# A change to a kernel

A Trainium2 kernel in raw Bass. Each change is traced through the code before it is run; then its result is given, and at the end why.

## The inputs

From the reference program:

~~~python
kernel_name = 'mk_decoder_preln_d1_seqx_r4_ac97d9'
~~~

The reference program's inputs, by name, type and shape:

~~~text
x: float32 [4, 512, 256]
ctx_1024: float32 [4, 512, 256]
mask_Bx1xSxS2_if1: int32 [4, 1, 512, 512]
L0_attn_ln_scale: float32 [256]
L0_attn_ln_bias: float32 [256]
L0_attn_w_qkv: float32 [256, 768]
L0_attn_w_proj: float32 [256, 256]
L0_attn_b_proj: float32 [256]
L0_xattn_Wq: float32 [256, 256]
L0_xattn_bq: float32 [256]
L0_xattn_Wk: float32 [256, 256]
L0_xattn_bk: float32 [256]
L0_xattn_Wv: float32 [256, 256]
L0_xattn_bv: float32 [256]
L0_xattn_Wo: float32 [256, 256]
L0_xattn_bo: float32 [256]
L0_ffn_gate_W: float32 [256, 8]
L0_ffn_mlp_W1: float32 [4, 256, 1024]
L0_ffn_mlp_b1: float32 [4, 1024]
L0_ffn_mlp_W2: float32 [4, 1024, 256]
L0_ffn_mlp_b2: float32 [4, 256]
L0_ffn_kan_ln_g0: float32 [4, 256]
L0_ffn_kan_ln_b0: float32 [4, 256]
L0_ffn_kan_sl_W0: float32 [4, 2048, 512]
L0_ffn_kan_sl_b0: float32 [4, 512]
L0_ffn_kan_ln_g1: float32 [4, 512]
L0_ffn_kan_ln_b1: float32 [4, 512]
L0_ffn_kan_sl_W1: float32 [4, 4096, 256]
L0_ffn_kan_sl_b1: float32 [4, 256]
~~~

## The kernel

This version passes the check below. Parts that the changes do not touch are left out, as marked.

~~~python
from contextlib import ExitStack
import numpy as np
import concourse.bass as bass
from concourse import mybir
F32 = mybir.dt.float32
F32R = mybir.dt.float32r
BF16 = mybir.dt.bfloat16
I32 = mybir.dt.int32
U32 = mybir.dt.uint32
ALU = mybir.AluOpType
ACT = mybir.ActivationFunctionType
AX_X = mybir.AxisListType.X
P = 128
B, S, D = 4, 512, 256
TT = S // P
NT = B * TT
KC = D // P
H, HD = 16, 16
HP = H // 2
HG = H // 4
GP = HP // HG
PAD = 32
EPS = 1e-5
MASKED = -2.0 ** 60
SCORE_SCALE = 1.0 / float(np.sqrt(HD))
# ... lines 26 to 36 left out
def inverse_deviation(settled, moments, variance, inverse, guess, bits):
# ... lines 38 to 40 left out
    settled(dve.tensor_scalar(inverse.bitcast(I32), bits.bitcast(I32), -1.0, float(0x5F3759DF), ALU.mult, ALU.add))
    for _ in range(3):
        settled(dve.tensor_tensor(guess, inverse, inverse, ALU.mult))
        settled(dve.tensor_tensor(guess, guess, variance, ALU.mult))
        settled(dve.tensor_scalar(guess, guess, -0.5, 1.5, ALU.mult, ALU.add))
        settled(dve.tensor_tensor(inverse, inverse, guess, ALU.mult))
def attention(nc, cross, X, psum, const, dram, load_constants=None, prepare_constants=None, store=None):
# ... lines 48 to 58 left out
    def items(g, first=False, last=False):
        units = [([], []) for _ in range(UNITS)]
        def put(u, *item, late=False):
            units[u][late].append(item)
        ahead, group = divmod(g + 2, HG)
        if not (last and ahead):
            for i, (at_k, at_q) in enumerate(((2, 3), (5, 6)) if g == 2 else ((0, 1), (2, 5))):
# ... lines 66 to 73 stand in the diff
            if cross:
                put(2, "MT", 0, TT - 1, late=True)
            put(6, "OUT", -1, 0)
            put(7, "OUT", -1, 1, late=True)
        if g == 1 and not last:
            if cross:
                put(1, "T", 1, 0, late=True)
                put(4, "T", 1, 1, late=True)
            put(5, "T", 1, SRC * KC - 2, late=True)
            put(6, "T", 1, SRC * KC - 1)
        if g == 2 and not last:
            put(0, "K", 1, 0)
            put(1, "Q", 1, 0)
            put(4, "V", 1, 0, late=True)
            put(5, "V", 1, 1, late=True)
        if g == 3 and not last:
            put(6, "K", 1, 1)
            put(7, "Q", 1, 1, late=True)
            if cross:
                for t in range(TT - 1):
                    put(2 * t + 2, "MT", 1, t, late=True)
        return units
    prologue = [("T", 0, i) for i in range(SRC * KC)]
    for c in range(KC):
        prologue += [("K", 0, c), ("Q", 0, c)]
        prologue += [(kind, 0, GP * c + i) for i in range(GP) for kind in ("KD", "QD")]
    SCORES_FROM = prologue.index(("QD", 0, GP - 1)) + 1
    prologue += [("V", 0, i) for i in range(2)]
    if cross:
# ... lines 103 to 109 stand in the diff
    SPLIT_OF = {("T", i): i for i in range(SRC * KC)}
    SPLIT_OF.update({(kind, c): SRC * KC + 2 * c + i for c in range(KC) for i, kind in enumerate(("K", "Q"))})
    with ExitStack() as ctx:
        def sb(name, shape, dt=F32):
            return ctx.enter_context(nc.sbuf_tensor(f"{k}_{name}", shape, dt))
        def sem(name):
# ... lines 116 to 123 left out
        full = sb("full", [P, 2, S])
        source_h, source_l = sb("source_h", [P, SRC, KC, S], F32R), sb("source_l", [P, SRC, KC, S], F32R)
        base_h, base_l = sb("base_h", [P, KC, 2, S], F32R), sb("base_l", [P, KC, 2, S], F32R)
        KT, V, max_cols = const["KT"], const["V"], const["max_cols"]
        QT = sb("QT", [P, HP, S], F32R)
        V_next = Z
# ... lines 130 to 136 stand in the diff
        if cross:
            bias_scaled = sem("bias_scaled")
        else:
            x_in, x_rest_in, cleared, marked = sem("x_in"), sem("x_rest_in"), sem("cleared"), sem("marked")
        new_stats = sem("new_stats")
# ... lines 142 to 146 left out
        scoresT_ready, probs_ready, inverted = sem("scoresT_ready"), sem("probs_ready"), sem("inverted")
        av_ready, o_out, norm_step = sem("av_ready"), sem("o_out"), sem("norm_step")
        if cross:
            CTX = sb("CTX", [P, TT, D])
            mask = sb("mask", [P, TT, S], I32)
            mask_bias, mask_biasT = sb("mask_bias", [P, TT, S], BF16), sb("mask_biasT", [P, TT, S], BF16)
# ... lines 153 to 164 left out
        def applied(dve, i, dst, src, b, t):
# ... lines 166 to 171 left out
            return dve.tensor_scalar(dst, src, mean, inv, ALU.subtract, ALU.mult)
# ... lines 173 to 196 left out
        def load(sp):
            def one(dst, src, loaded):
                with nc.allow_non_contiguous_dma(reason="the biases and gains, once"):
                    sp.dma_start(dst, src).then_inc(loaded, 16)
# ... lines 201 to 220 left out
        def normalise_first(dve):
# ... lines 222 to 232 left out
            if cross:
                dve.wait_ge(small_in, SMALL)
                dve.tensor_scalar(bias_kq[:, :, 1], bias_kq[:, :, 1], SCORE_SCALE, None, ALU.mult).then_inc(bias_scaled, 1)
# ... lines 236 to 242 left out
        def mark_keys(act):
            act.wait_ge(const_in, 48)
            for j in range(4):
                rows = KT[96:P, :, :].rearrange("p (g j) s -> p g j s", j=4)[:, :, j, :]
                act.copy(rows, const["select_max"][96:P, j:j + 1].unsqueeze(2).to_broadcast([32, HG, S])
# ... lines 248 to 252 left out
        def clear(pool):
            for n, (at, value) in enumerate(((max_cols[:].bitcast(F32), 0.0), (V[:], 0.0),
                                             (V[:, :, :, HD:HD + 1], 1.0))):
# ... lines 256 to 270 left out
        def next_item(at):
            return at[0], at[1] + 1
# ... lines 273 to 276 left out
        def wait_read(eng, at):
            eng.wait_ge(item_read[at[1] % 2], at[0] * (IN_ROUND // 2) + at[1] // 2 + 1)
        with nc.Block() as block:
# ... lines 280 to 301 left out
            def _(pool):
                def add_residual(b):
                    tiles = bias_out[:].unsqueeze(1).to_broadcast([P, TT, D])
# ... lines 305 to 323 left out
                def place_values(b, g):
                    at = V_next[:].rearrange("p t (h d) -> p t h d", h=H)
                    pool.sem_inc(const["pool_waited"], 1)
                    pool.tensor_copy(V[:, :, 4 * g:4 * g + 4, 0:HD], at[:, :, 4 * g:4 * g + 4, :]).then_inc(v_placed, 1)
                def convert_mask(b, t):
                    pool.sem_inc(const["pool_waited"], 1)
                    pool.tensor_scalar(mask_bias[:, t, :], mask[:, t, :], 0.0, MASKED,
                                       ALU.is_equal, ALU.mult).then_inc(mask_ready, 1)
                def split_weighted(b, g, n):
                    at = b * (2 * HG) + 2 * g + 2
                    o = OT[:, g % 2, :]
                    wait_read(pool, n)
                    pool.sem_inc(const["pool_waited"], 1)
                    pool.tensor_scalar(OT_h[:, g, :], o, 1.0, 0.0, ALU.mult, ALU.add).then_inc(norm_step, 1)
                    pool.wait_ge(norm_step, at + 1)
                    pool.tensor_tensor(OT_l[:, g, :], o, OT_h[:, g, :].bitcast(F32), ALU.subtract).then_inc(norm_step, 1)
                def prepare():
                    pool.sem_inc(norm_step, 2)
# ... lines 342 to 346 left out
                    for i, item in enumerate(prologue):
# ... lines 348 to 363 left out
                        if item == ("V", 0, 0):
                            pool.wait_ge(small_in, SMALL)
                            add_residual(0)
                        if item == ("V", 0, 1):
# ... lines 368 to 370 left out
                def step(b, g, n, first, last):
                    for u, (early, late) in enumerate(items(g, first, last)):
# ... lines 373 to 378 left out
                            add_residual(b + 1)
                        if u == 5 and g == 3 and not last:
                            for v in range(3):
                                pool.wait_ge(av_ready, b * NT + 4 * v + 4)
                                place_values(b + 1, v)
                        if u == 5 and g == 0 and not first:
# ... lines 385 to 391 stand in the diff
                            n = next_item(n)
                        if not cross and u in SPLIT_AT:
                            split.cut(pool, b, len(SPLIT_AT) * g + SPLIT_AT.index(u))
                n = sections(pool, prepare, step)
                split_weighted(B - 1, HG - 1, next_item(n))
                pool.wait_ge(norm_step, 2 * HG * B + 2)
            @block.tensor
            def _(pe):
                ident, ident_b, ident_r = const["ident"], const["ident_b"], const["ident_r"]
                def item_products(item, b, n):
                    kind, ahead, i = item
                    b = b + ahead
                    out = bank_of(n)
                    if n[1] >= 2:
                        wait_read(pe, (n[0], n[1] - 2))
                    if kind == "T":
# ... lines 408 to 412 left out
                        for t in range(TT):
                            ins = pe.transpose(out[:, t * P:(t + 1) * P], what[:, t, c * P:(c + 1) * P], ident)
                    elif kind in ("K", "Q"):
# ... lines 416 to 424 left out
                    elif kind == "V":
# ... lines 426 to 436 left out
                    elif kind in ("KD", "QD"):
                        c, which = i // 4, "KQ".index(kind[0])
                        pe.wait_ge(low_ready, b * SPLITS + SPLIT_OF[kind[0], c] + 1)
                        for part, x in enumerate((base_h, base_l)):
                            ins = pe.matmul(out, const["select"][:, i % 4, which, part, :], x[:, c, which, :],
                                            start=(part == 0), stop=(part == 1))
                    elif kind == "MT":
                        pe.wait_ge(mask_ready, b * TT + TT)
                        for t in range(TT):
                            ins = pe.transpose(out[:, 0:S // 2].bitcast(BF16)[:, t * P:(t + 1) * P],
                                               mask_bias[:, t, i * P:(i + 1) * P], ident_b)
                    elif kind == "M":
                        pe.wait_ge(max_split, b * HG + i + 1)
# ... lines 450 to 466 stand in the diff
                            at = slice(t * P, (t + 1) * P)
                            terms = [(OT_h[:, g, at], w[:, g, :]) for g in range(HG) for w in (wo_h, wo_l)]
                            terms += [(OT_l[:, g, at], wo_h[:, g, :]) for g in range(HG)]
                            for j, (lhsT, rhs) in enumerate(terms):
                                ins = pe.matmul(out[:, (t % 2) * D:(t % 2 + 1) * D], lhsT, rhs,
# ... lines 472 to 480 left out
                def scores_transposed(b, g, u, i):
# ... lines 482 to 485 left out
                    elif c == 0 and not (isinstance(b, int) and b == 0):
# ... lines 487 to 490 left out
                    if cross:
                        ins = pe.matmul(out_c, ident_b, mask_biasT[:, t, :], start=False, stop=True)
                    ins.then_inc(scoresT_ready, 1)
                def weighted_values(b, g, t):
# ... lines 495 to 499 left out
                    for j in range(4):
                        ins = pe.matmul(psum[PAD * j:PAD * j + PAD, O_BANK, :], V[:, t, 4 * g + j, :],
                                        probsT[:, t % 2, j, :], start=(t == 0), stop=(t == TT - 1),
                                        tile_position=(0, PAD * j))
                    ins.then_inc(av_ready, 1)
                def prepare():
# ... lines 506 to 508 left out
                    for i, item in enumerate(prologue[:-1]):
# ... lines 510 to 514 left out
                        if i == SCORES_FROM:
                            for back in (1, 2):
                                wait_read(pe, (0, i - back))
# ... lines 518 to 523 left out
                def step(b, g, n, first, last):
                    ahead, group = divmod(g + 1, HG)
                    after = 0 if g == 1 or first else len(items((g - 1) % HG, last=last)[-1][1])
                    for back in (1, 2):
                        wait_read(pe, (n[0], n[1] - after - back))
                    s = 0
                    for u, (early, late) in enumerate(items(g, first, last)):
# ... lines 531 to 538 left out
                        for item in early:
                            item_products(item, b, n)
                            n = next_item(n)
# ... lines 542 to 548 left out
                        for item in late:
                            item_products(item, b, n)
                            n = next_item(n)
                n = sections(pe, prepare, step)
                weighted_values(B - 1, HG - 1, TT - 1)
                for item in END:
                    item_products(item, B - 1, n)
                    n = next_item(n)
            @block.scalar
            def _(act):
                def read_item(item, b, n):
# ... lines 560 to 564 left out
                    src = bank_of(n)
                    if kind in ("T", "K", "Q"):
# ... lines 567 to 573 left out
                        for out in (full[:, s % 2, :], hi):
                            if kind == "T" and cross:
                                ins = act.activation(out, src, ACT.Copy)
                            elif kind == "T":
                                ins = act.activation(out, src, ACT.Identity, bias=ln_affine[:, 1, i:i + 1],
                                                     scale=ln_affine[:, 0, i:i + 1])
                            else:
                                scale = SCORE_SCALE if kind == "Q" else 1.0
                                if cross:
                                    bias = bias_kq[:, i, "KQ".index(kind):"KQ".index(kind) + 1]
                                    ins = act.activation(out, src, ACT.Identity, bias=bias, scale=scale)
                                else:
                                    ins = act.activation(out, src, ACT.Copy, scale=scale)
                    elif kind == "KD":
                        for j in range(2):
                            ins = act.activation(KT[0:96, 2 * i + j, :], src[0:96], ACT.Copy,
                                                 scale=const["keep_head"][0:96, j:j + 1])
                    elif kind == "QD":
                        ins = act.copy(QT[:, i, :], src)
                    elif kind == "M":
                        ins = act.copy(QT[96:P, GP * i:GP * i + GP, :],
                                       src[96:P].unsqueeze(1).to_broadcast([32, GP, S]))
# ... lines 596 to 605 left out
                def take_weighted(b, g):
                    act.wait_ge(av_ready, b * NT + TT * g + TT)
                    if not (isinstance(b, int) and b == 0 and g < 2):
                        act.wait_ge(norm_step, b * (2 * HG) + 2 * g)
                    act.copy(OT[:, g % 2, :], psum[:, O_BANK, :]).then_inc(o_out, 1)
# ... lines 611 to 625 left out
                def step(b, g, n, first, last):
                    for u, (early, late) in enumerate(items(g, first, last)):
                        for item in early:
                            read_item(item, b, n)
                            n = next_item(n)
# ... lines 631 to 633 left out
                        for item in late:
                            read_item(item, b, n)
                            n = next_item(n)
                sections(act, prepare, step)
                take_weighted(B - 1, HG - 1)
            @block.vector
            def _(dve):
# ... lines 641 to 647 stand in the diff
                    two = src.rearrange("p (t e) -> p t e", t=2)
                    if kind == "V":
                        if not (isinstance(b, int) and b == 0):
                            dve.wait_ge(v_placed, b * HG)
                        out = V_next[:, 2 * i:2 * i + 2, :]
                        if cross:
                            ins = dve.tensor_tensor(out, two, bias_v[:].unsqueeze(1).to_broadcast([P, 2, D]), ALU.add)
                        else:
# ... lines 656 to 668 stand in the diff
                        ins = dve.tensor_tensor(Xi, two, Xi, ALU.add)
                    ins.then_inc(item_read[n[1] % 2], 1)
                    if kind == "OUT":
                        wait_read(dve, n)
                        dve.sem_inc(const["vector_waited"], 1)
# ... lines 674 to 676 left out
                def layer_norm_tile(b, k, steps):
# ... lines 678 to 684 left out
                    src = tile_of(X, b, t) if i == 0 else X1[:, t, :]
                    dst = Z[:, t, :] if i == LN - 1 else X1[:, t, :]
                    ins = applied(dve, i, dst, src, b, t)
# ... lines 688 to 710 left out
                def prepare():
                    normalise_first(dve)
                    if not cross:
                        dve.wait_ge(x_rest_in, 16)
                        scratch = OT[:].rearrange("p i (t d) -> p (i t) d", d=D)
# ... lines 716 to 720 left out
                def step(b, g, n, first, last):
# ... lines 722 to 725 left out
                    for u, (early, late) in enumerate(items(g, first, last)):
# ... lines 727 to 733 left out
                        for item in early + late:
                            read_item(item, b, n)
                            n = next_item(n)
                n = sections(dve, prepare, step)
                for item in END:
                    read_item(item, B - 1, n)
                    n = next_item(n)
# ... lines 741 to 746 left out
G = 8
GRID = np.linspace(-1.2, 0.2, G).astype(np.float32)
# ... lines 749 to 751 left out
GROUPS = (2 * B * S + E * (GS - 1)) // GS
REGION = B * S
# ... lines 754 to 765 left out
def experts(nc, X, psum, const, dram, store):
# ... lines 767 to 786 left out
            def sb(name, shape, dt=F32):
                return before.enter_context(nc.sbuf_tensor(name, shape, dt))
# ... lines 789 to 806 left out
def make_router(nc, ctx, X, psum, const, dram, share, hT_h, hT_l, rows):
    STEPS = (3 * TT + 15) + TT - 2 + 2 + 2 * TT + 4 + 2 + 1
    def sb(name, shape, dt=F32):
        return ctx.enter_context(nc.sbuf_tensor(f"r_{name}", shape, dt))
# ... lines 811 to 817 left out
    hT = sb("hT", [P, KC, S])
# ... lines 819 to 838 left out
    def tensor(pe, b):
        ident = const["ident"]
        def h_transposes():
# ... lines 842 to 844 left out
            for c in range(KC):
                for t in range(TT):
                    ins = pe.transpose(pair[:, c, t * P:(t + 1) * P], Hn[:, t, c * P:(c + 1) * P], ident)
# ... lines 848 to 855 left out
        def biases():
            pe.wait_ge(shares_ready, b + 1)
            for t in range(TT):
                ins = pe.transpose(pair[0:N8, 1, t * P:(t + 1) * P], shares[:, t, :], ident)
# ... lines 860 to 866 left out
    def scalar(act, b):
        def copy_h():
# ... lines 869 to 871 left out
            act.copy(hT_h[:, :, bass.ds(b * S, S)], pair).then_inc(high_ready, 1)
# ... lines 873 to 883 left out
    def low_part(pool, b):
        at = bass.ds(b * S, S)
# ... lines 886 to 895 left out
    def vector(dve, b, settled=None):
# ... lines 897 to 899 left out
        def statistics(src):
            for t in range(TT):
                settled.link(dve.bn_stats(stats[:, t, :], src(t)))
# ... lines 903 to 908 left out
        def norm_h():
            for t in range(TT):
                at = b * TT + t
                mean = x_moments[:].rearrange("p t w -> p (t w)")[:, bass.ds(2 * at, 1)]
                ins = dve.tensor_scalar(Hn[:, t, :], Xt(t), mean, x_inverse[:, bass.ds(at, 1)],
                                        ALU.subtract, ALU.mult)
# ... lines 915 to 918 left out
        def norm_h0():
            dve.wait_ge(h_ready, b + 1)
            statistics(lambda t: Hn[:, t, :])
            for t in range(TT):
                row = rows[:, bass.ds(b * TT + t, 1), 0:D].rearrange("p o d -> p (o d)")
                ins = dve.tensor_scalar(row, Hn[:, t, :], moments[:, t, 0:1], inverse[:, t:t + 1],
                                        ALU.subtract, ALU.mult)
# ... lines 926 to 934 left out
        def find_chances():
            dve.wait_ge(exp_ready, b + 1)
            settled(dve.reciprocal(inv_total[:], total[:]))
            settled(dve.tensor_tensor(chance[:], expd[:], inv_total[:].unsqueeze(2).to_broadcast([P, TT, N8]),
                                      ALU.mult))
# ... lines 940 to 943 left out
        def find_places():
# ... lines 945 to 950 left out
            settled(dve.reciprocal(pair_inv[:], pair_sum[:]))
            settled(dve.tensor_tensor(pair_share[:, tiles, :], best[:, :, 0:2],
                                      pair_inv[:].unsqueeze(2).to_broadcast([P, TT, 2]), ALU.mult))
        def find_shares():
            wide = [P, TT, 2, N8]
            settled(dve.tensor_tensor(picked[:], const["experts"].unsqueeze(1).unsqueeze(1).to_broadcast(wide),
                                      where_f[:, tiles, :].unsqueeze(3).to_broadcast(wide), ALU.is_equal))
            settled(dve.tensor_tensor(picked[:], picked[:], pair_share[:, tiles, :].unsqueeze(3).to_broadcast(wide),
                                      ALU.mult))
            dve.tensor_tensor(shares[:], picked[:, :, 0, :], picked[:, :, 1, :], ALU.add).then_inc(shares_ready, 1)
            dve.wait_ge(shares_ready, b + 1)
            settled(dve.tensor_tensor(share[:, tiles, :], shares[:],
                                      const["signs"].unsqueeze(1).to_broadcast([P, TT, N8]), ALU.mult))
# ... lines 964 to 976 left out
class Dispatch:
    STEPS = 30
    def __init__(self, nc, ctx, psum, const, dram, rows, router, table, store):
        def sb(name, shape, dt=F32):
            return ctx.enter_context(nc.sbuf_tensor(f"d_{name}", shape, dt))
        def sem(name):
            return ctx.enter_context(nc.semaphore(f"d_{name}"))
        self.nc, self.const, self.dram, self.rows, self.router, self.table, self.store = (
            nc, const, dram, rows, router, table, store)
        self.psum = psum[:, R_BANK, 0:2 * NT * E].rearrange("p (w t e) -> p w t e", w=2, e=E)
        self.sums = sb("sums", [P, 2, P])
# ... lines 988 to 999 left out
    def load_sums(self, sp):
        sp.dma_start(self.sums[:], self.dram["sums"]).then_inc(self.router.weights_in, 16)
    def load(self, sp):
        sp.wait_ge(self.blank_ready, 2)
        n = (SPARE + GS) // P
        sp.dma_start(self.store.listed.rearrange("(n p) d -> p n d", p=P),
                     self.blank[:].unsqueeze(1).to_broadcast([P, n, ROW])).then_inc(self.cleared, 16)
# ... lines 1007 to 1011 left out
    def choose(self, dve):
# ... lines 1013 to 1016 left out
        self.settled(dve.tensor_tensor(
            self.onehot[:], self.const["experts"][:, E:N8].unsqueeze(1).unsqueeze(1).to_broadcast(wide),
            r.where_f[:].unsqueeze(3).to_broadcast(wide), ALU.is_equal))
        dve.tensor_tensor(self.chosen[:], self.onehot[:, :, 0, :], self.onehot[:, :, 1, :],
                          ALU.add).then_inc(self.chosen_ready, 1)
    def rank(self, pe):
        pe.wait_ge(self.chosen_ready, 1)
        pe.wait_ge(self.router.x_done, B)
        for w in range(2):
            ins = pe.matmul(self.psum[:, w].rearrange("p t e -> p (t e)"), self.sums[:, w, :],
                            self.chosen[:].rearrange("p t e -> p (t e)"), start=True, stop=True)
        ins.then_inc(self.ranks_psum, 1)
    def find_places(self, dve):
        settled, const, scan, r = self.settled, self.const, self.scan, self.router
# ... lines 1031 to 1034 left out
        for i in range(4):
            back = 8 - (1 << i)
            settled(dve.tensor_tensor(scan[:, (i + 1) % 2, 8:, :], scan[:, i % 2, 8:, :],
                                      scan[:, i % 2, back:back + NT, :], ALU.add))
        settled(dve.tensor_tensor(self.place[:], scan[:, 0, 8:, :], ranks, ALU.add))
        settled(dve.tensor_tensor(self.place[:], self.place[:], totals, ALU.subtract))
        settled(dve.tensor_tensor(self.place[:], self.place[:],
                                  const["regions"].unsqueeze(1).to_broadcast([P, NT, E]), ALU.add))
        settled(dve.tensor_tensor(self.spot[:], self.onehot[:], self.place[:].unsqueeze(2).to_broadcast(wide), ALU.mult))
# ... lines 1044 to 1046 left out
        dve.tensor_scalar(self.rows[:, :, D + 1], r.pair_share[:, :, 0], -1.0, None,
                          ALU.mult).then_inc(self.shares_ready, 1)
    def name_groups(self, dve):
        settled, const = self.settled, self.const
# ... lines 1051 to 1057 left out
        settled(dve.tensor_scalar(self.hop[:], self.size[:], float(-GS), float(REGION), ALU.mult, ALU.add))
        settled(dve.tensor_tensor(self.past[:], const["numbers"].unsqueeze(2).to_broadcast(wide),
# ... lines 1060 to 1077 left out
    def send_second(self, pool):
        pool.wait_ge(self.sent, 16 * NT)
        pool.tensor_scalar(self.rows[:, :, D + 1], self.router.pair_share[:, :, 1], -1.0, 0.0,
                           ALU.mult, ALU.add).then_inc(self.shares_ready, 1)
# ... lines 1082 to 1088 left out
class KanSplit:
    RAW = 4
    def __init__(self, nc, ctx, name, const, dram, store, first, each, signals, done=0, rooms=None):
        def sb(what, depth, dt=F32):
            return ctx.enter_context(nc.sbuf_tensor(f"{name}_{what}", [P, depth, CHUNK], dt))
        assert each % self.RAW == 0
        self.const, self.dram, self.store, self.first, self.each = const, dram, store, first, each
# ... lines 1096 to 1101 left out
    def ends_of(self, e, n):
        one, i = bass.ds(e, 1), self.first + n
        if i < KC * G:
            c, g = divmod(i, G)
            src = self.dram["kan_sl_W0"].rearrange("e (c p g) n -> c g e p n", p=P, g=G)[c, g, one]
            src = src.rearrange("o p n -> p o n")
# ... lines 1108 to 1111 left out
        src = self.dram["kan_sl_W1"].rearrange("e (c p g) n -> c e p g n", p=P, g=G)[c, one, :, at, :]
        src = src.rearrange("o p g n -> (o p) g n")
        dst = self.store.w1.rearrange("e g p (x q n) -> x q e p g n", x=2, q=4)[:, c, one, :, at, :]
        return src, [dst[x].rearrange("o p g n -> (o p) g n") for x in range(2)]
    def fetch(self, sp, e, n):
        src, _ = self.ends_of(e, n)
# ... lines 1118 to 1121 left out
    def keep(self, sp, e, n):
        _, dst = self.ends_of(e, n)
        sp.wait_ge(self.low_ready, self.done + e * self.each + n + 1)
        for to, part in zip(dst, (self.high, self.low)):
            sp.dma_start(to, part[:, n % 2].bitcast(F32).rearrange("p (g n) -> p g n", g=to.shape[1])
                         ).then_inc(self.kept[n % 2], 16)
# ... lines 1128 to 1139 left out
    def cut(self, pool, e, n):
# ... lines 1141 to 1145 left out
        pool.tensor_scalar(high, raw, 1.0, 0.0, ALU.mult, ALU.add).then_inc(self.high_ready, 1)
# ... lines 1147 to 1149 left out
def mlp_experts(nc, X, psum, const, dram, share, hT_h, hT_l, router, dispatch, split, early, first, table, store, summed_in):
# ... lines 1151 to 1156 left out
    with ExitStack() as ctx:
        def sb(name, shape, dt=F32):
            return ctx.enter_context(nc.sbuf_tensor(f"m_{name}", shape, dt))
# ... lines 1160 to 1172 left out
        with nc.Block() as block:
            @block.sync
            def _(sp):
# ... lines 1176 to 1192 left out
                sp.dma_start(store.summed[B * S:B * S + P, :], dispatch.blank[:, 0:D]).then_inc(summed_in, 16)
# ... lines 1194 to 1211 left out
            def _(pool):
                def split_weights(e):
                    done = e * 2 * FC
                    def split_chunk(i, f):
# ... lines 1216 to 1221 left out
                        pool.tensor_scalar(hi, raw[:, i, f], 1.0, 0.0, ALU.mult, ALU.add).then_inc(high_ready, 1)
# ... lines 1223 to 1337 left out
            def _(dve):
# ... lines 1339 to 1347 left out
                def add_output(turn, e, batch):
                    dve.wait_ge(down_used, turn * FC + FC)
                    for t in range(TT):
                        tile = batch * TT + t
                        Xt = X[:, bass.ds(tile, 1), :].rearrange("p o d -> p (o d)")
                        dve.scalar_tensor_tensor(Xt, psum[:, DOWN_BANK + t // 2, t % 2 * D:(t % 2 + 1) * D],
                                                 share_flat[:, bass.ds(tile * N8 + e, 1)], Xt,
                                                 ALU.mult, ALU.add).then_inc(x_done, 1)
                share_flat = share[:].rearrange("p t e -> p (t e)")
                def chunks(turn, route=False, last=False):
# ... lines 1358 to 1360 left out
                    for f in range(FC):
# ... lines 1362 to 1371 left out
                        if isinstance(turn, int) and turn == B:
                            if f == 0:
                                dispatch.choose(dve)
                            elif f == 2:
                                dispatch.find_places(dve)
                            elif f == 5:
# ... lines 1378 to 1390 left out
class KanParams:
    def __init__(self, nc, ctx, dram):
        def sb(name, shape, dt=F32):
            return ctx.enter_context(nc.sbuf_tensor(f"k_{name}", shape, dt))
# ... lines 1395 to 1409 left out
    def prepare(self, dve):
        dve.wait_ge(self.params_in, 16 * (4 + E))
        for affine in (self.affine0, self.affine1):
            dve.tensor_scalar(affine[:], affine[:], 0.5, None, ALU.mult).then_inc(self.params_ready, 1)
        dve.wait_ge(self.params_ready, 2)
ROOMS = 3
def kan_experts(nc, psum, const, early, first, table, store, summed_in):
# ... lines 1417 to 1420 left out
    ident = const["ident"]
# ... lines 1422 to 1432 left out
    with ExitStack() as ctx:
        def sb(name, shape, dt=F32):
            return ctx.enter_context(nc.sbuf_tensor(f"k_{name}", shape, dt))
# ... lines 1436 to 1455 left out
        z_out, z_tile, norm_step, z_normed, h1T_psum, a_step, a1_ready = (
            sem("z_out"), sem("z_tile"), sem("norm_step"), sem("z_normed"), sem("h1T_psum"), sem("a_step"),
            sem("a1_ready"))
        y_ready, added = sem("y_ready"), sem("added")
        with nc.Block() as block:
# ... lines 1461 to 1501 left out
            def _(pool):
                def scatter(turn):
                    for t in range(GT):
# ... lines 1505 to 1511 left out
                        pool.indirect_dma_start(
                            out=store.summed, out_offset=bass.IndirectOffsetOnAxis(ap=token[:, t:t + 1], axis=0),
                            in_=Y[:, t, :], in_offset=None, bounds_check=B * S + P - 1, oob_is_err=True,
# ... lines 1515 to 1550 left out
            def _(pe):
# ... lines 1552 to 1561 left out
                def h0_transposes(turn):
# ... lines 1563 to 1565 left out
                    for c in range(KC):
                        for t in range(GT):
                            ins = pe.transpose(psum[:, H_BANK, (c * GT + t) * P:(c * GT + t + 1) * P],
                                               taken[:, t, c * P:(c + 1) * P], ident)
                    ins.then_inc(h0T_psum, 1)
                def h1_transposes(turn):
# ... lines 1572 to 1574 left out
                    for c in range(C2):
                        for t in range(GT):
                            n = c * GT + t
                            ins = pe.transpose(psum[:, T_BANK + n // 4, n % 4 * P:(n % 4 + 1) * P],
                                               Z[:, t, c * P:(c + 1) * P], ident)
# ... lines 1580 to 1612 left out
            def _(dve):
# ... lines 1614 to 1627 left out
                def h0_affine(turn, e):
# ... lines 1629 to 1631 left out
                    for c in range(KC):
                        at = bass.ds(e * KC + c, 1)
                        ins = dve.tensor_scalar(a0[:, c, :], psum[:, H_BANK, c * GS:(c + 1) * GS],
                                                gains0[:, at], shifts0[:, at], ALU.mult, ALU.add)
                        ins.then_inc(a0_ready, 1) if c == KC - 1 else ins.then_inc(a_step, 1)
                def h1_affine(turn, e):
# ... lines 1638 to 1640 left out
                    for c in range(C2):
                        at = bass.ds(e * C2 + c, 1)
                        ins = dve.tensor_scalar(a1[:, c, :], psum[:, T_BANK + c // 2, c % 2 * GS:(c % 2 + 1) * GS],
                                                gains1[:, at], shifts1[:, at], ALU.mult, ALU.add)
                        ins.then_inc(a1_ready, 1) if c == C2 - 1 else ins.then_inc(a_step, 1)
                def evacuate(turn, e):
# ... lines 1647 to 1649 left out
                    for t in range(GT):
                        ins = dve.scalar_tensor_tensor(Z[:, t, :], psum[:, Z_BANK + t, :], -1.0,
                                                       early.bias0[:, bass.ds(e, 1), :].rearrange("p o n -> p (o n)"),
                                                       ALU.mult, ALU.add)
                        ins.then_inc(z_out, 1) if t == GT - 1 else ins.then_inc(z_tile, 1)
                def layer_norm(turn):
                    steps = Count(dve, norm_step, turn * STEPS)
# ... lines 1657 to 1665 left out
                    for t in range(GT):
                        ins = dve.tensor_scalar(Z[:, t, :], Z[:, t, :], moments[:, t, 0:1], inverse[:, t:t + 1],
                                                ALU.subtract, ALU.mult)
# ... lines 1669 to 1680 left out
                def output(turn):
                    dve.wait_ge(unit_used, unit1(turn, U1 - 1) + 1)
                    dve.wait_ge(meta_step, 2 * turn + 2)
                    for t in range(GT):
                        dve.tensor_scalar(Y[:, t, :], psum[:, Y_BANK, t * D:(t + 1) * D], share[:, t:t + 1], None,
                                          ALU.mult).then_inc(y_ready, 1)
# ... lines 1687 to 1717 left out
                output(TURNS - 2)
                for u in range(U1):
                    basis(unit1(TURNS - 1, u), u, room1(TURNS - 1, u))
                    if u == U1 // 2:
                        pass_on(TURNS - 1, last=True)
# ... lines 1723 to 1729 stand in the diff
    marks[:, 8:16] = np.arange(8)
    marks[:, 16:24] = np.where(np.arange(8) < 4, 1, -1)
    marks[:, 28:36] = -0.5 * GRID
    marks[:, 36:40] = np.arange(E) * REGION - FAR
    marks[:, 40:40 + GROUPS + 1] = np.arange(GROUPS + 1)
    marks[:, 60:76] = np.arange(NT) * P + np.arange(P)[:, None]
    marks[:, 76] = B * S + np.arange(P)
    sums = np.zeros((P, 2, P), np.float32)
    sums[:, 0, :] = np.triu(np.ones((P, P)), 1)
    sums[:, 1, :] = 1
    select = np.zeros((P, 4, 2, 2, P), np.float32)
    for pair in range(4):
        for which, parts in enumerate(((0, 1, 0), (0, 0, 1))):
            for place, part in enumerate(parts):
# ... lines 1744 to 1763 stand in the diff
                 "split": split_signals(nc, ctx)}
        with ExitStack() as inner:
            def sb(name, shape, dt=F32):
                return inner.enter_context(nc.sbuf_tensor(name, shape, dt))
            ident_r = sb("ident_r", [P, P], F32R)
            select = sb("select", [P, 4, 2, 2, P], F32R)
            const.update(ident_r=ident_r[:], select=select, KT=sb("KT", [P, H, S], F32R),
                         V=sb("V", [P, TT, H, PAD]), max_cols=sb("max_cols", [P, TT, P], F32R))
            def load_constants(sp):
                sp.dma_start(marks[:], dram["marks"]).then_inc(const_in, 16)
                sp.dma_start(ident[:], dram["ident"]).then_inc(const_in, 16)
# ... lines 1775 to 1782 stand in the diff
            attention(nc, True, X, psum, const, dram)
        experts(nc, X, psum, const, dram, store)
INPUTS = {
    "x": "x", "ctx": "ctx_1024", "mask": "mask_Bx1xSxS2_if1",
    "ln_scale": "L0_attn_ln_scale", "ln_bias": "L0_attn_ln_bias", "b_proj": "L0_attn_b_proj",
# ... lines 1788 to 1795 left out
RESHAPED = {"x": (B * S, D), "ctx": (B * S, D), "mask": (B, S, S)}
def attention_weights(w_qkv, w_proj, Wq, Wk, Wv, Wo):
    def columns(three):
        return np.ascontiguousarray(three.reshape(KC, P, 3, D).transpose(1, 0, 2, 3))
    def padded(w):
        out = np.zeros((4, PAD, HG, D), w.dtype)
        out[:, 0:HD] = w.reshape(HG, 4, HD, D).transpose(1, 2, 0, 3)
        return out.reshape(P, HG, D)
    return {"s_qkv": columns(w_qkv.reshape(D, D, 3).transpose(0, 2, 1)), "s_out": padded(w_proj),
            "x_qkv": columns(np.stack([Wq.T, Wk.T, Wv.T], axis=1)), "x_out": padded(Wo.T)}
def kernel(**inputs):
# ... lines 1807 to 1810 left out
    for name, given in INPUTS.items():
        a = np.ascontiguousarray(inputs[given])
        arrays[name] = a.reshape(RESHAPED.get(name, a.shape))
    arrays.update(attention_weights(*(np.asarray(inputs[f"L0_{name}"]) for name in (
        "attn_w_qkv", "attn_w_proj", "xattn_Wq", "xattn_Wk", "xattn_Wv", "xattn_Wo"))))
    dram = {name: nc.dram_tensor(f"in_{name}", a.shape, mybir.dt.from_np(a.dtype), kind="ExternalInput").ap()
            for name, a in arrays.items()}
    out = nc.dram_tensor("out", (B * S + P, D), F32, kind="ExternalOutput").ap()
    build(nc, dram, out)
    result = run_bass_kernel_spmd(nc, [{f"in_{name}": a for name, a in arrays.items()}], core_ids=[0])
    return result.results[0]["out"][0:B * S].reshape(B, S, D)
~~~

## The check

Each version is built for the chip and then run in the instruction-level simulator with its race detector on. The run must end, and the outputs must be finite and agree with the reference within bounds. A version can fail by a data race, a semaphore race, a deadlock, NaN or inf, wrong values, a read of memory that it has not written, or a refusal by the build. The simulator fills memory that was never written with NaN and refuses most reads of bytes that still belong to an earlier tile.

## Change 1, to the kernel above

~~~diff
--- before.py
+++ after.py
@@ -66,8 +66,7 @@
                 put(at_k, "KD", ahead, GP * group + i)
                 put(at_q, "QD", ahead, GP * group + i, late=(g == 2 and i == 0))
         if not first:
-            put(2, "SUM", -1 if g == 0 else 0, (g - 1) % HG, late=True)
-            put(4, "R", -1 if g == 0 else 0, (g - 1) % HG)
+            put(2, "N", -1 if g == 0 else 0, (g - 1) % HG, late=True)
         if not (last and g == HG - 1):
             put(7, "M", *divmod(g + 1, HG))
         if g == 0 and not first:
@@ -103,7 +102,7 @@
         prologue += [("MT", 0, t) for t in range(TT)]
     prologue += [("M", 0, 0)]
     count = lambda units: sum(len(early + late) for early, late in units)
-    END = [("SUM", 0, HG - 1), ("R", 0, HG - 1), ("OUT", 0, 0), ("OUT", 0, 1)]
+    END = [("N", 0, HG - 1), ("OUT", 0, 0), ("OUT", 0, 1)]
     IN_FIRST = len(prologue) + count(items(0, first=True))
     IN_ROUND = sum(count(items(g)) for g in range(HG))
     assert IN_ROUND % 2 == 0
@@ -130,7 +129,7 @@
         neg_max = sb("neg_max", [P, 2, TT, 4])
         probsT = sb("probsT", [P, 2, 4, S])
         OT = sb("OT", [P, 2, S])
-        inv_sums, inv_rows = sb("inv_sums", [P, TT, 4]), sb("inv_rows", [P, TT, 4, PAD])
+        inv_rows = sb("inv_rows", [P, S])
         OT_h, OT_l = sb("OT_h", [P, HG, S], F32R), sb("OT_l", [P, HG, S], F32R)
         weights_in, wo_in, small_in = sem("weights_in"), sem("wo_in"), sem("small_in")
         w_high, w_low, const_in = sem("w_high"), sem("w_low"), const["in"]
@@ -385,7 +384,7 @@
                             pool.wait_ge(av_ready, b * NT)
                             place_values(b, 3)
                         for item in early + late:
-                            if item[0] == "R":
+                            if item[0] == "N":
                                 split_weighted(b + item[1], item[2], n)
                             elif item[0] in ("T", "K", "Q"):
                                 low_part(item, b + 1, n)
@@ -450,17 +449,9 @@
                         for t in range(TT):
                             ins = pe.matmul(out[:, t * P:(t + 1) * P], max_cols[:, t, :], ident_r,
                                             start=True, stop=True)
-                    elif kind == "SUM":
+                    elif kind == "N":
                         pe.wait_ge(o_out, b * HG + i + 1)
-                        for t in range(TT):
-                            ins = pe.matmul(out[:, 4 * t:4 * t + 4], OT[:, i % 2, t * P:(t + 1) * P],
-                                            const["pick_sums"], start=True, stop=True)
-                    elif kind == "R":
-                        for back in (1, 2):
-                            wait_read(pe, (n[0], n[1] - back))
-                        for t in range(TT):
-                            ins = pe.matmul(out[:, t * P:(t + 1) * P], inv_rows[:, t].rearrange("p j d -> p (j d)"),
-                                            ident, start=True, stop=True)
+                        ins = pe.matmul(out, const["spread"], OT[:, i % 2, :], start=True, stop=True)
                     elif kind == "OUT":
                         pe.wait_ge(norm_step, b * (2 * HG) + 2 * HG + 2)
                         for t in (2 * i, 2 * i + 1):
@@ -641,7 +632,7 @@
                 def read_item(item, b, n):
                     kind, ahead, i = item
                     b = b + ahead
-                    if kind not in ("V", "MT", "SUM", "R", "OUT"):
+                    if kind not in ("V", "MT", "N", "OUT"):
                         return
                     wait_item(dve, n)
                     src = bank_of(n)
@@ -656,13 +647,12 @@
                             ins = dve.tensor_copy(out, two)
                     elif kind == "MT":
                         ins = dve.tensor_copy(mask_biasT[:, i, :], src[:, 0:S // 2].bitcast(BF16))
-                    elif kind == "SUM":
-                        dve.reciprocal(inv_sums[:].rearrange("p t j -> p (t j)"), src[:, 0:4 * TT]).then_inc(inverted, 1)
+                    elif kind == "N":
+                        o = OT[:, i % 2, :]
+                        dve.wait_ge(norm_step, b * (2 * HG) + 2 * i + 2)
+                        dve.reciprocal(inv_rows[:], src).then_inc(inverted, 1)
                         dve.wait_ge(inverted, b * HG + i + 1)
-                        ins = dve.tensor_copy(inv_rows[:], inv_sums[:].unsqueeze(3).to_broadcast([P, TT, 4, PAD]))
-                    elif kind == "R":
-                        o = OT[:, i % 2, :]
-                        ins = dve.tensor_tensor(o, o, src, ALU.mult)
+                        ins = dve.tensor_tensor(o, o, inv_rows[:], ALU.mult)
                     elif kind == "OUT":
                         Xi = X[:, bass.ds(b * TT + 2 * i, 2), :]
                         dve.wait_ge(residual_step, (b + 1) * (1 if cross else 2))
@@ -1723,7 +1713,6 @@
                 output(TURNS - 1)
 def constants_on_host():
     marks = np.zeros((P, 80), np.float32)
-    marks[np.arange(4) * PAD + HD, 24 + np.arange(4)] = 1
     for j in range(4):
         marks[[96 + j, 100 + j], j] = 1
     marks[0:48, 4] = marks[48:96, 5] = 1
@@ -1744,20 +1733,23 @@
                 for head in range(2):
                     for d in range(HD):
                         select[2 * HD * pair + HD * head + d, pair, which, part, 48 * head + HD * place + d] = 1
-    return {"ident": np.eye(P, dtype=np.float32), "marks": marks, "select": select, "sums": sums}
+    spread = np.zeros((P, P), np.float32)
+    for j in range(4):
+        spread[j * PAD + HD, j * PAD:(j + 1) * PAD] = 1
+    return {"ident": np.concatenate([np.eye(P, dtype=np.float32), spread], axis=1), "marks": marks, "select": select, "sums": sums}
 def build(nc, dram, out):
     with ExitStack() as ctx:
         def keep(name, shape, dt=F32):
             return ctx.enter_context(nc.sbuf_tensor(name, shape, dt))
         store = Store(nc, out)
         X = keep("X", [P, NT, D])
-        ident, ident_b, marks = keep("ident", [P, P]), keep("ident_b", [P, P], BF16), keep("marks", [P, 80])
+        ident, ident_b, marks = keep("ident", [P, 2 * P]), keep("ident_b", [P, P], BF16), keep("marks", [P, 80])
         psum = ctx.enter_context(nc.psum_tensor("psum", [P, 8, 512], F32))
         const_in, const_ready, vector_waited, pool_waited = (
             ctx.enter_context(nc.semaphore(n)) for n in (
                 "const_in", "const_ready", "vector_waited", "pool_waited"))
-        const = {"ident": ident[:], "ident_b": ident_b[:], "select_max": marks[:, 0:4], "keep_head": marks[:, 4:6],
-                 "experts": marks[:, 8:16], "signs": marks[:, 16:24], "pick_sums": marks[:, 24:28],
+        const = {"ident": ident[:, 0:P], "spread": ident[:, P:2 * P], "ident_b": ident_b[:], "select_max": marks[:, 0:4], "keep_head": marks[:, 4:6],
+                 "experts": marks[:, 8:16], "signs": marks[:, 16:24],
                  "grid": marks[:, 28:36], "regions": marks[:, 36:40], "numbers": marks[:, 40:40 + GROUPS + 1],
                  "tokens": marks[:, 60:76], "spare": marks[:, 76:77],
                  "x_stats": keep("x_stats", [P, NT, 6]), "in": const_in, "ready": const_ready, "vector_waited": vector_waited, "pool_waited": pool_waited,
@@ -1775,8 +1767,8 @@
                 sp.dma_start(select_in[:], dram["select"]).then_inc(const_in, 16)
             def prepare_constants(dve):
                 dve.wait_ge(const_in, 48)
-                dve.tensor_copy(ident_b[:], ident[:]).then_inc(const_ready, 1)
-                dve.tensor_copy(ident_r[:], ident[:]).then_inc(const_ready, 1)
+                dve.tensor_copy(ident_b[:], ident[:, 0:P]).then_inc(const_ready, 1)
+                dve.tensor_copy(ident_r[:], ident[:, 0:P]).then_inc(const_ready, 1)
                 dve.tensor_copy(select[:], select_in[:]).then_inc(const_ready, 1)
             with nc.sbuf_tensor("select_in", [P, 4, 2, 2, P], F32) as select_in:
                     attention(nc, False, X, psum, const, dram, load_constants, prepare_constants, store)
~~~

### Trace

**Step 1. The diff, hunk by hunk.**
- `items`: `SUM` (unit 2 late) and `R` (unit 4) become one `N` at unit 2 late. This touches item numbers, PSUM item banks and `item_read` counts.
- `END`: four items become three: `N`, `OUT`, `OUT`.
- Buffers: `inv_sums` goes, and `inv_rows` becomes `[P, S]`.
- Pool `step`: `split_weighted` is called at `N` with that item's `n`.
- PE: two product kinds become one matmul, `spread` against `OT[:, i % 2, :]`, N=512.
- DVE `read_item`: the kind list changes. The `N` branch waits on `norm_step`, takes a reciprocal into `inv_rows`, waits on `inverted`, and multiplies `o` in place.
- Host constants: `pick_sums` goes, and `ident` becomes [128, 256] with `spread` in its second half.
- `build`: `ident` is `[P, 2 * P]`, the const dictionary is re-sliced, and `prepare_constants` copies `ident[:, 0:P]`.

**Step 2. Is the arithmetic of `spread` right?** `spread[j * PAD + HD, j * PAD:(j + 1) * PAD] = 1` gives out[m, n] = OT[32·(m // 32) + 16, n]. Row 16 of each 32-row group is the column of ones in `V` (`V[:, :, :, HD:HD + 1], 1.0`), hence the softmax sum. All 128 output rows are covered by j = 0..3, so the reciprocal never sees a zero row that the matmul made. The values agree with the old two-step form.

**Step 3. Are the operands legal?** The output is 512 fp32 columns, exactly one 2 KiB bank, which is the Trainium skill's PSUM limit for one matmul. The stationary operand is a [128, 128] fp32 slice. The reciprocal has one PSUM input; the multiply has two SBUF inputs, both starting at partition 0. These are legal.

**Step 4. Who writes `spread` before its first read?** `sp.dma_start(ident[:], dram["ident"])` now moves [128, 256] on both sides, still with one increment of 16, so `const_in` still reaches 48 after three loads. `prepare_constants` waits for 48 and raises `const_ready`. The PE wait at its start is left out, but the first `N` waits on `o_out`, which follows projections, scores and values that depend on those constants. The two `tensor_copy` shapes are [P, P] on both sides. No printed line still reads `const["pick_sums"]`.

**Step 5. Space.** `ident` grows by 512 bytes per partition for the whole kernel, and the attention scope gives back 64 bytes. The total cannot be formed from the printed lines.

**Step 6. Item parity.** Each round loses one item per g, four in all, so `IN_ROUND` stays even and its assertion holds. `items(0, first=True)` had neither removed item, so `IN_FIRST` is unchanged. `wait_read` uses the recomputed `IN_ROUND`, so the general counts follow.

**Step 7. Does the new DVE wait deadlock inside the rounds?** Pool starts with `pool.sem_inc(norm_step, 2)`, and each split adds 2. DVE at `N` waits for 8b + 2i + 2.
- b=0, i=0: it waits for 2, met by the initial increment.
- b=1, i=2: it waits for 14. Splits before that one number 4 + 2 = 6, giving 2 + 12 = 14, met.
- b=3, i=3: it waits for 32. Fifteen splits give 2 + 30 = 32, met.

The wait means that the previous group's split is done. That split itself waited for the read of the previous `N`, so the old multiply's read of `inv_rows` has finished before the reciprocal overwrites it. The `inverted` wait orders the reciprocal before the multiply.

**Step 8. Is `OT` reused safely?** PE reads `OT[:, i % 2, :]`; DVE overwrites it only after the matmul's completion through `wait_item`. Pool reads it after `wait_read(pool, n)`. `take_weighted(b, g)` waits for 8b + 2g, which is the split of group g-2. For b=0, g=2 that is 4 = 2 + 2, correct.

**Step 9. Waits that went with `R`.** `R` made PE wait for both preceding items. In cross attention, `MT` (tile 3) at g=0 unit 2 late follows `N`. After it come `QD` at unit 5, whose `n - 2` is `N`, and `OUT` at unit 6, whose `n - 2` is `MT`. Whether `scores_transposed` for tile 3 precedes that `OUT` lies in left-out lines. A race there is possible only in the second attention.

**Step 10. The tail after the last section.** PE and DVE both take `n = sections(...)` and walk `END` from that `n`. With n = (r, m), the items are now `N` at m, `OUT 0` at m+1 and `OUT 1` at m+2.

Pool's tail is printed, and no hunk alters it:

`n = sections(pool, prepare, step)`
`split_weighted(B - 1, HG - 1, next_item(n))`

Before the change m+1 was `R`, whose read was the normalising multiply. Does `next_item(n)` still name the normalising item? It now names m+1, which is `OUT 0`. Inside `step` the call uses the item's own `n`, so the tail is the odd one out.

**Step 11. Following that wait.** `split_weighted` begins with `wait_read(pool, n)`, on `item_read[(m+1) % 2]` at r·(IN_ROUND // 2) + (m+1) // 2 + 1. That count includes the read of `OUT 0` itself. `N` at m and `OUT 1` at m+2 increment the other parity, so neither can supply it.

DVE increments it for `OUT 0` only after PE's `OUT 0` products. PE stands first at `pe.wait_ge(norm_step, b * (2 * HG) + 2 * HG + 2)`, with b = 3: 24 + 8 + 2 = 34. `norm_step` is at 32 after fifteen splits in the rounds. The missing 2 come only from the split that Pool has not begun.

So Pool waits for DVE's read of `OUT 0`, DVE waits for PE's product, and PE waits for Pool's two increments. No other printed instruction raises `norm_step`. The cycle exists on every schedule.

**Step 12. Weighing.** The cycle is met at the end of the first, self-attention call, before cross attention and its possible `mask_biasT` race from step 9. Space is open but its growth is small. The in-round arithmetic and orders hold. The forecast is a hang in the self-attention tail, with Pool, PE and DVE waiting on each other around `norm_step` 32 against 34.

Verdict before the run: it deadlocks (chance of passing: 3 in 100).

### Result

The version deadlocked.

~~~text
DeadlockException: Deadlock detected!
simulate(): machine quiescent with 40 timeline(s) still parked — deadlock:
  core 0 I-2214: parked on SemWait { wait: SyncWait { sync_type: semaphore, id: 140, ant_name: Some("s_norm_step"), wait_mode: sem_ge_imm, wait_value: Some(34), wait_reg: None }, receive_overhead_ns: 29 }
  core 0 I-2231: parked on Dev
~~~

## Trying a fix

Steps 10 and 11: I-2214's `s_norm_step` wait for 34 is the tail cycle; the message is cut at I-2231. Pool must name `N` by `n`. Step 9's wait, lost with `R`, likely ordered `mask_biasT` before scores, so unit 4 restores it.

~~~diff
--- before.py
+++ after.py
@@ -393,5 +393,5 @@
                             split.cut(pool, b, len(SPLIT_AT) * g + SPLIT_AT.index(u))
                 n = sections(pool, prepare, step)
-                split_weighted(B - 1, HG - 1, next_item(n))
+                split_weighted(B - 1, HG - 1, n)
                 pool.wait_ge(norm_step, 2 * HG * B + 2)
             @block.tensor
@@ -528,4 +528,6 @@
                         next_scores()
                         scores_transposed(b, g, u, 0)
+                        if cross and g == 0 and u == 4 and not first:
+                            wait_read(pe, (n[0], n[1] - 1))
                         for item in early:
                             item_products(item, b, n)
~~~

Pool now waits for the read of `N`, which needs no later split, so its two increments take `norm_step` from 32 to 34 and release `OUT`. At unit 4 of g=0 the preceding item is `MT`, whose read needs nothing later from PE, so the added wait should close no cycle. The left-out score schedule and any second fault that the hang hid remain the main risks. Chance of passing: 83 in 100.

The patched version passed the check.

The run confirms the tail's new item: with `n` the simulated kernel ends; the patched version was not run on a chip. That hunk cures the fault. The unit 4 hunk rests on a guess at left-out lines of `scores_transposed` and was not tested alone, so its need is not proven.

## Why change 1 failed

A wait must not depend on an increment that comes only after it. The code gives this rule: `split_weighted` waits before it raises `norm_step`. Before the change `next_item(n)` named `R`, whose read was the normalising multiply and needed nothing from this split. A chip, not run, would hang too, since these semaphore waits are in the program; the Trainium skill's hang page lists unsatisfiable waits as a cause.

The trace in hindsight. The forecast was right, and steps 10 and 11 decided it. The recount agrees: 2 + 15·2 = 32, and 8·3 + 8 + 2 = 34. Step 9 rested on left-out lines of `scores_transposed`, and steps 4 and 5 on the left-out PE start and an untotalled space. The failing version was built and simulated with the larger `ident`, so space was no obstacle. The patched version passes with `R` still removed, but it adds a wait on `MT` at unit 4, so its run does not tell whether the `mask_biasT` race suspected in step 9 exists without that wait.

To carry over. When items are added to, merged in or removed from a shared numbered sequence, re-derive every relative index into it, such as `next_item(n)` in a tail after the loop, and check that the item now named does not depend on something that the caller does only after its wait.
